# A change to a kernel

A Trainium2 kernel in raw Bass for eight cores. Each change is traced through the code before it is run; then its result is given, and at the end why.

## The inputs

The reference program's inputs, by name, type and shape, before any split over the cores:

~~~text
L0_attn_a_x: float32 [8, 2048, 1024]
L0_attn_a_Wq: float32 [1024, 1024]
L0_attn_a_Wk: float32 [1024, 1024]
L0_attn_a_Wv: float32 [1024, 1024]
L0_attn_b_norm1_w: float32 [1024]
L0_attn_b_Wq: float32 [1024, 1024]
L0_attn_b_Wk: float32 [1024, 1024]
L0_attn_b_Wv: float32 [1024, 1024]
L0_attn_b_beta_w: float32 [1024, 1]
L0_attn_b_beta_b: float32 [1]
L0_attn_b_Wo: float32 [1024, 1024]
L0_attn_b_alpha_logit: float32 [1024]
L0_attn_b_norm2_w: float32 [1024]
L0_attn_b_w_gate: float32 [1024, 2048]
L0_attn_b_w_up: float32 [1024, 2048]
L0_attn_b_w_down: float32 [2048, 1024]
L0_ffn_w_router: float32 [1024]
L0_ffn_W1: float32 [1024, 4096]
L0_ffn_b1: float32 [4096]
L0_ffn_W2: float32 [4096, 1024]
L0_ffn_b2: float32 [1024]
~~~

## The kernel

This version passes the check below. Parts that the changes do not touch are left out, as marked.

~~~python
import numpy as np
import ml_dtypes
from contextlib import ExitStack
import concourse.bass as bass
import concourse.mybir as mybir
from concourse.bass_utils import run_bass_kernel_spmd
F32 = mybir.dt.float32
BF16 = mybir.dt.bfloat16
I32 = mybir.dt.int32
AF = mybir.ActivationFunctionType
ALU = mybir.AluOpType
AX = mybir.AxisListType.X
BF = ml_dtypes.bfloat16
P = 128
B = 8
T = 2048
D = 1024
# ... lines 18 to 21 left out
NT = T // P
ND = D // P
# ... lines 24 to 29 left out
def build_consts():
# ... lines 31 to 35 left out
    ii = np.arange(P)[None, :]
# ... lines 37 to 42 left out
    c['nlater'] = (T - 1 - tok).astype(np.float32)
    c['nident16'] = (-np.eye(P, dtype=np.float32)).astype(BF)
    c['eps_ln'] = np.full((P, 1), 1e-05, dtype=np.float32)
    c['eps_rms'] = np.full((P, 1), 1e-06, dtype=np.float32)
# ... lines 47 to 49 left out
SIGNALS = [
    [('a_wv0', 16), ('ab_xrl0', 64), ('ab_m_dmm', 32)],
    [('a_wv1', 16), ('ab_xrl1', 64), ('ab_m_xadd', 64)],
# ... lines 53 to 70 stand in the diff
    [('a_qev', 16), ('ab_wos', 1)],
    [('a_stat', 32), ('ab_pmm', 64)],
    [('a_coef', 32), ('ab_pev', 64)],
# ... lines 74 to 151 left out
class Mem:
# ... lines 153 to 155 left out
    def sb(self, name, shape, dtype):
        return self.es.enter_context(self.nc.sbuf_tensor(name, list(shape), dtype))
    def ps(self, name, shape, dtype=F32):
        return self.es.enter_context(self.nc.psum_tensor(name, list(shape), dtype))
def build_nc():
# ... lines 161 to 163 left out
    wD = {}
    for nm, shape in [('aWq', [D, D]), ('aWk', [D, D]), ('aWv', [D, D]), ('f_router', [1, D]), ('fW1', [D, FF]), ('fb1', [P, FF // P]), ('fW2', [FF, D]), ('fb2', [1, D]), ('b_n1', [P, D // P]), ('bWq', [D, D]), ('bWk', [D, D]), ('bWv', [D, D]), ('b_betaw', [P, D // P]), ('b_betab', [1, 1]), ('bWo', [D, D]), ('b_alpha', [P, D // P]), ('b_n2', [P, D // P]), ('b_gate', [D, HID]), ('b_up', [D, HID]), ('b_down', [HID, D])]:
        wD[nm] = nc.dram_tensor(nm, shape, F32, kind='ExternalInput').ap()
    cD = {}
    for nm, arr in consts.items():
        dt = BF16 if arr.dtype == BF else F32
        cD[nm] = nc.dram_tensor('c_' + nm, list(arr.shape), dt, kind='ExternalInput').ap()
# ... lines 171 to 178 left out
def emit(b, consts, cD, wD, x_all, out, sel_dram, y_dram):
# ... lines 180 to 188 left out
    def sem(name):
        return handles[name]
    def at(name, count):
        return bases[name] + count
    def total(name):
        return totals[name]
    bc_reg = nc.gpsimd.alloc_register('bc_reg')
    bc2_reg = nc.gpsimd.alloc_register('bc2_reg')
    x_tok = b.sb('x_tok', (P, NT * D), F32)
    cS = {}
    for nm, arr in consts.items():
        dt = BF16 if arr.dtype == BF else F32
        cS[nm] = b.sb('cs_' + nm, arr.shape, dt)
    st = {nm: b.sb('st_' + nm, (P, NT), F32) for nm in ['rstd', 'nmr', 'rstd1']}
    ag2 = b.sb('st_ag2', (P, 2 * NT), F32)
# ... lines 204 to 221 left out
    bn12 = mv[:, 0:12 * NT]
    ab_v8, ab_rec8, ab_sq8 = (dotw[:, k * 2 * NT:(k + 1) * 2 * NT] for k in range(3))
    m_rec, m_score, m_dot, m_a1, m_a2, m_red = (coef[:, k * NT:(k + 1) * NT] for k in range(6))
# ... lines 225 to 244 stand in the diff
    def stage_psum(name):
        es_ps = ExitStack()
        pa = [es_ps.enter_context(nc.psum_tensor(f'{name}_a{i}', [P, 512], F32)) for i in range(6)]
# ... lines 248 to 262 stand in the diff
    def emit_attn_a():
        wv32 = at_kib('wv32', (P, ND * D), F32, 0)
        y_fm = at_kib('y_fm', (P, ND * T), BF16, 0)
        wq16 = at_kib('wq16', (P, ND * D), BF16, 32)
        wk16 = at_kib('wk16', (P, ND * D), BF16, 32)
        ring = at_kib('ring', (P, 2 * NSLOT * D), F32, 48)
        wvd = at_kib('wvd', (P, D), F32, 32)
        s_fm = at_kib('s_fm', (P, 2 * T), F32, 66)
        decay = at_kib('decay', (P, T), F32, 100)
        wvs_bc = at_kib('wvs_bc', (P, D), F32, 112)
        ownln = at_kib('ownln', (P, D), BF16, 116)
        ownfm = at_kib('ownfm', (P, D), BF16, 118)
        y16 = at_kib('y16', (P, D), BF16, 120)
# ... lines 276 to 298 left out
        def attn_a_sync(s):
            for h in range(2):
                s.dma_start(out=wv32[:, 4 * h * D:4 * (h + 1) * D].rearrange('p (k n) -> p k n', k=4),
                            in_=wD['aWv'].rearrange('(k p) n -> p k n', p=P)[:, 4 * h:4 * h + 4, :]).then_inc(sem(f'a_wv{h}'), 16)
            for u in range(NUNIT):
                if u >= NSLOT:
                    old = u - NSLOT
                    s.wait_ge(sem('a_ymm'), at('a_ymm', old + 1))
                    if old % 4 == 0:
                        s.wait_ge(sem('a_ownln'), at('a_ownln', old // 4 + 1))
# ... lines 309 to 313 left out
        def attn_a_gpsimd(g):
            g.reg_mov(bc_reg, T // 2 - 1)
            g.reg_mov(bc2_reg, T - 1)
            for nm in consts:
                g.dma_start(out=cS[nm][:, :], in_=cD[nm]).then_inc(sem('ld_c'), 16)
            g.wait_ge(sem('a_wvmm'), at('a_wvmm', 1))
            g.dma_start(out=wq16[:, :].rearrange('p (k n) -> p k n', k=ND),
                        in_=wD['aWq'].rearrange('(k p) n -> p k n', p=P)).then_inc(sem('a_wq'), 16)
            for gi in range(NGRP):
                g.wait_ge(sem('a_coef'), at('a_coef', gi + 1))
                for j in range(4):
# ... lines 325 to 327 left out
                    g.tensor_scalar(out=diag_of(n), in0=cS['ident32'][:, :], scalar1=coef[:, n:n + 1], scalar2=1.0,
                                    op0=ALU.mult, op1=ALU.mult).then_inc(sem('a_diag'), 1)
            g.wait_ge(sem('a_qmm'), at('a_qmm', NT))
# ... lines 331 to 338 stand in the diff
                tt = c + side * (NT // 2)
                g.wait_ge(sem('a_prod'), at('a_prod', i + 1))
                if i >= 4:
                    g.wait_ge(sem(f'a_xadd{i % 4}'), at(f'a_xadd{i % 4}', 16 * (i // 4)))
                g.dma_start(out=x_tok[:, tt * D:(tt + 1) * D], in_=x_all[0, tt * P:(tt + 1) * P, :],
                            accum_op=ALU.add).then_inc(sem(f'a_xadd{i % 4}'), 16)
                if i == 7:
                    g.dma_start(out=mod_buf[0]['w1'][:, :].rearrange('p (k n) -> p k n', k=ND),
                                in_=wD['fW1'].rearrange('(k p) n -> p k n', p=P)[:, :, 0:D]).then_inc(sem('v0_ldw1'), 16)
                if i == 11:
                    g.dma_start(out=mod_buf[0]['w2'][:, :].rearrange('p (k n) -> p k n', k=ND),
                                in_=wD['fW2'].rearrange('(k p) n -> p k n', p=P)[:, 0:ND, :]).then_inc(sem('v0_ldw2'), 16)
        @blk.scalar
        def attn_a_scalar(s):
            def stats(gi):
# ... lines 354 to 362 left out
                for q, j in enumerate(js):
                    n = 4 * gi + j
                    ii = s.activation(out=scr_s[:, q * D:(q + 1) * D], in_=x_tile(n), func=AF.Square, scale=-1.0 / 32.0,
                                      bias=mv[:, 2 * n:2 * n + 1], accum_out=mv[:, 2 * n + 1:2 * n + 2])
                ii.then_inc(sem('a_stat'), 1)
            def own_norm(tt):
# ... lines 369 to 375 left out
                s.activation(out=ownln[:, :], in_=x_tile(B * tt), func=AF.Identity, scale=orst[:, tt:tt + 1],
                             bias=onmr[:, tt:tt + 1]).then_inc(sem('a_ownln'), 1)
# ... lines 378 to 389 left out
            ii.then_inc(sem('a_wvsum_s'), 1)
# ... lines 391 to 397 left out
            for i in range(NT):
# ... lines 399 to 406 left out
                s.activation(out=scr_s[:, D:2 * D], in_=x_tok[:, tt * D:(tt + 1) * D], func=AF.Square, scale=-1.0 / 32.0,
                             bias=ag2[:, 2 * tt:2 * tt + 1], accum_out=ag2[:, 2 * tt + 1:2 * tt + 2]).then_inc(sem('a_tstat'), 1)
        @blk.tensor
        def attn_a_tensor(t):
# ... lines 411 to 415 left out
            ii.then_inc(sem('a_wvmm'), 1)
# ... lines 417 to 428 left out
            def own_project(tt):
                t.wait_ge(sem('a_ownln'), at('a_ownln', tt + 1))
                if tt >= 1:
                    t.wait_ge(sem('a_ownev'), at('a_ownev', tt))
                for dt in range(ND):
                    ii = t.transpose(out=trq[:, dt * P:(dt + 1) * P], in_=ownln[:, dt * P:(dt + 1) * P],
                                     identity=cS['ident16'][:, :])
# ... lines 436 to 448 left out
            def y_transpose(tt):
# ... lines 450 to 452 left out
                for dt in range(ND):
                    ii = t.transpose(out=try_[:, dt * P:(dt + 1) * P], in_=y16[:, dt * P:(dt + 1) * P],
                                     identity=cS['ident16'][:, :])
# ... lines 456 to 478 left out
        def attn_a_vector(v):
# ... lines 480 to 534 left out
            v.wait_ge(sem('a_wvsum_s'), at('a_wvsum_s', 1))
            v.wait_ge(sem('ld_c'), at('ld_c', total('ld_c')))
# ... lines 537 to 541 left out
            v.wait_ge(sem('a_wvmm'), at('a_wvmm', 1))
# ... lines 543 to 562 left out
            v.memset(decay[:, :], GAMMA)
            v.drain()
            def router_dot(i):
# ... lines 566 to 574 stand in the diff
                v.tensor_tensor_scan(out=sc[:, 1:T], data0=decay[:, 1:T], data1=mps[c % 2][:, 1:T], initial=0.0,
                                     op0=ALU.mult, op1=ALU.add).then_inc(sem('a_scan'), 1)
# ... lines 577 to 579 left out
                for side in range(2):
                    tt = c + side * (NT // 2)
                    v.tensor_tensor(out=x_tok[:, tt * D:(tt + 1) * D], in0=x_tok[:, tt * D:(tt + 1) * D],
                                    in1=sc[:, side::2], op=ALU.mult).then_inc(sem('a_prod'), 1)
# ... lines 584 to 588 left out
    def bn_tile_hook(v, tt):
        v.drain()
        v.bn_stats(bn12[:, 12 * tt:12 * tt + 6], x_tok[:, tt * D:tt * D + 512])
        v.bn_stats(bn12[:, 12 * tt + 6:12 * tt + 12], x_tok[:, tt * D + 512:(tt + 1) * D])
    def emit_mod(inv):
        V = f'v{inv}_'
        NQ4 = FF // D
# ... lines 596 to 601 stand in the diff
        selv = sel_dram.ap()
        xn32 = xn.bitcast(F32)
        xni = xn.bitcast(I32)
        meta_w = xn32[:, :].rearrange('p (tt e) -> p tt e', tt=NT)[:, :, 513]
        meta_i = xni[:, :].rearrange('p (tt e) -> p tt e', tt=NT)[:, :, 512]
        sel_i = sel_tok.bitcast(I32)[:, :].rearrange('p (c e) -> p c e', c=8)[:, :, 512]
        sel_w = sel_tok.bitcast(F32)[:, :].rearrange('p (c e) -> p c e', c=8)[:, :, 513]
        es_ps = ExitStack()
        bc = es_ps.enter_context(nc.psum_tensor(V + 'bc', [P, T], F32))
        rk = es_ps.enter_context(nc.psum_tensor(V + 'rk', [P, 512], F32))
        selps = [es_ps.enter_context(nc.psum_tensor(V + f'selps{i}', [P, D], BF16)) for i in range(2)]
        es_ps.close()
        es_ps = ExitStack()
# ... lines 615 to 618 left out
        def mod_gpsimd(g):
            for tt in range(NT):
                g.wait_ge(sem(V + 'idx'), at(V + 'idx', tt // 4 + 1))
                g.wait_ge(sem(V + 'xn'), at(V + 'xn', tt + 1))
# ... lines 623 to 625 left out
            for q in range(1, NQ4):
                g.wait_ge(sem(V + 'h1mm'), at(V + 'h1mm', 16 * q))
                g.dma_start(out=w1[:, :].rearrange('p (k n) -> p k n', k=ND),
                            in_=wD['fW1'].rearrange('(k p) n -> p k n', p=P)[:, :, q * D:(q + 1) * D]).then_inc(sem(V + 'ldw1'), 16)
                g.wait_ge(sem(V + 'h2mm'), at(V + 'h2mm', 16 * q))
                g.dma_start(out=w2[:, :].rearrange('p (k n) -> p k n', k=ND),
                            in_=wD['fW2'].rearrange('(k p) n -> p k n', p=P)[:, q * ND:(q + 1) * ND, :]).then_inc(sem(V + 'ldw2'), 16)
            if inv == 0:
                g.wait_ge(sem(V + 'h1mm'), at(V + 'h1mm', 64))
                g.dma_start(out=bwk[:, :].rearrange('p (k n) -> p k n', k=ND), in_=wD['bWk'].rearrange('(k p) n -> p k n', p=P)).then_inc(sem('ab_wk_ld'), 16)
# ... lines 636 to 664 left out
            v.reciprocal(out=m_rec[:, :], in_=m_rec[:, :]).then_inc(sem(V + 'inv'), 1)
# ... lines 666 to 687 left out
                ii.then_inc(sem(V + 'cmp'), 1)
# ... lines 689 to 724 left out
        def mod_scalar(s):
            s.wait_ge(sem(V + 'inv'), at(V + 'inv', 1))
# ... lines 727 to 730 left out
            for tt in range(NT):
                s.activation(out=xn[:, tt * SELW:tt * SELW + D], in_=x_tok[:, tt * D:(tt + 1) * D], func=AF.Identity,
                             scale=st['rstd'][:, tt:tt + 1], bias=st['nmr'][:, tt:tt + 1]).then_inc(sem(V + 'xn'), 1)
            for tt in range(NT):
                s.activation(out=x_tok[:, tt * D:(tt + 1) * D], in_=x_tok[:, tt * D:(tt + 1) * D], func=AF.Identity,
                             scale=st['rstd1'][:, tt:tt + 1], bias=st['nmr'][:, tt:tt + 1]).then_inc(sem(V + 'xln'), 1)
            s.wait_ge(sem('ld_fb1'), at('ld_fb1', 16))
            s.wait_ge(sem(V + 'meta'), at(V + 'meta', 1))
            for n in range(64):
# ... lines 740 to 742 left out
                s.activation(out=h1q[:, ft * D + h * 512:ft * D + (h + 1) * 512], in_=h1ps[n % 4][:, :], func=AF.Gelu_apprx_tanh,
                             bias=fb1_s[:, q * 8 + ft:q * 8 + ft + 1]).then_inc(sem(V + 'gelu'), 1)
            for rt in range(8):
                s.wait_ge(sem(V + 'h2ev'), at(V + 'h2ev', 48 + 2 * rt + 2))
                s.activation(out=acc[:, rt * D:(rt + 1) * D], in_=acc[:, rt * D:(rt + 1) * D], func=AF.Identity,
                             scale=w_sel[:, rt:rt + 1]).then_inc(sem(V + 'fin'), 1)
        @blk.tensor
        def mod_tensor(t):
# ... lines 751 to 760 left out
                t.wait_ge(sem(V + 'cmp'), at(V + 'cmp', J + 1))
# ... lines 762 to 767 left out
            for c in range(8):
# ... lines 769 to 771 left out
                for dt in range(ND):
                    ii = t.transpose(out=selps[c % 2][:, dt * P:(dt + 1) * P], in_=sel_tok[:, c * SELW + dt * P:c * SELW + (dt + 1) * P],
                                     identity=cS['ident16'][:, :])
# ... lines 775 to 806 left out
    ab_rstd = bstat[:, 32:48]
    ab_ms = bstat[:, 48:64]
# ... lines 809 to 815 left out
    ab_s1 = yag[:, 48:64]
    ab_e1 = yag[:, 64:80]
    n1w = yag[:, 0:8]
# ... lines 819 to 829 stand in the diff
        v_fm = at_kib('v_fm', (P, ND * T), BF16, 0)
        q_fm = at_kib('q_fm', (P, ND * T), BF16, 0)
        u_tok = at_kib('u_tok', (P, NT * D), BF16, 34)
        h_fm = at_kib('h_fm', (P, ND * T), BF16, 66)
        gq3 = at_kib('gq3', (P, 16384), BF16, 66)
        k_fm = at_kib('k_fm', (P, ND * T), BF16, 98)
        inv_mt = at_kib('inv_mt', (P, NT * P), BF16, 130)
        rot_b = at_kib('rot_b', (P, 2 * D), BF16, 130)
        xt16 = x_tok.bitcast(BF16)
# ... lines 839 to 864 left out
        def fm_sb(buf, sb, dt, lo=0, hi=512):
# ... lines 866 to 893 left out
            return lst[il * n // 4:(il + 1) * n // 4]
        def tile_no(kind, I, j):
# ... lines 896 to 901 stand in the diff
            g.dma_start(out=n1w, in_=wD['b_n1']).then_inc(sem(V + 'vecs'), 16)
            g.dma_start(out=n2w, in_=wD['b_n2']).then_inc(sem(V + 'vecs'), 16)
            g.dma_start(out=alph, in_=wD['b_alpha']).then_inc(sem(V + 'vecs'), 16)
            g.dma_start(out=btw, in_=wD['b_betaw']).then_inc(sem(V + 'vecs'), 16)
            g.dma_start(out=swv_tmp[0:1, 0:1], in_=wD['b_betab']).then_inc(sem(V + 'vecs'), 16)
            g.wait_ge(sem(V + 'hem'), at(V + 'hem', 4))
            g.dma_start(out=bwo.rearrange('p (k n) -> p k n', k=ND), in_=wD['bWo'].rearrange('(k p) n -> p k n', p=P)).then_inc(sem(V + 'wo_ld'), 16)
            g.wait_ge(sem(V + 'hem'), at(V + 'hem', 8))
            g.dma_start(out=bwq.rearrange('p (k n) -> p k n', k=ND), in_=wD['bWq'].rearrange('(k p) n -> p k n', p=P)).then_inc(sem(V + 'wq_ld'), 16)
        @blk.sync
        def attn_b_sync(s):
            s.wait_ge(sem('v0_sadd'), at('v0_sadd', 128))
            xv_ = x_tok[:, :].rearrange('p (tt d) -> p tt d', tt=NT)
# ... lines 915 to 917 left out
            for i in range(NT):
                if i % 4 == 0:
                    if i < 8:
                        s.wait_ge(sem(V + 'pmm'), at(V + 'pmm', 32 * (i // 4 + 1)))
                    else:
                        s.wait_ge(sem(V + 'omm'), at(V + 'omm', i))
                if i >= 4:
                    s.wait_ge(sem(V + 'xl'), at(V + 'xl', i - 3))
                s.dma_start(out=x_tok[:, i * D:(i + 1) * D], in_=y_dram[i * P:(i + 1) * P, :]).then_inc(sem(V + f'xrl{i % 4}'), 16)
        @blk.vector
        def attn_b_vector(v):
# ... lines 929 to 1001 left out
            for g, kind, lev in INV:
# ... lines 1003 to 1008 left out
                                    in1=cS['ident16'][:, :].unsqueeze(1).to_broadcast([P, 4, P]), op=ALU.add).then_inc(sem(V + 'invTe'), 1)
# ... lines 1010 to 1015 left out
                else:
                    v.wait_ge(sem(V + 'invC'), at(V + 'invC', k))
                    v.drain()
                    v.tensor_tensor(out=inv_mt[:, cols], in0=bankC[:, :], in1=inv_mt[:, cols], op=ALU.add).then_inc(sem(V + 'invCe'), 1)
# ... lines 1020 to 1027 left out
            def qk_evict(I, j):
# ... lines 1029 to 1032 left out
                if j >= 4 * I:
                    ii = v.tensor_tensor(out=dst[:, jj * P:(jj + 1) * P], in0=bankQ[:, jj * P:(jj + 1) * P],
                                         in1=cS['mask_jle'][:, :], op=ALU.mult)
# ... lines 1036 to 1039 left out
                ii.then_inc(sem(V + 'tev1'), 1)
            def o_add(i):
                v.wait_ge(sem(V + 'xl'), at(V + 'xl', i + 1))
                v.wait_ge(sem(V + 'omm'), at(V + 'omm', i + 1))
                for h in range(2):
                    lo = i * D + h * 512
# ... lines 1046 to 1051 stand in the diff
            for i in range(NT):
# ... lines 1053 to 1058 stand in the diff
                v.wait_ge(sem(V + 'umm0'), at(V + 'umm0', i + 1))
                v.tensor_copy(u_tok[:, i * D:i * D + 512], w_ps(i, 0)[:, :]).then_inc(sem(V + 'uev0'), 1)
                if i >= 1:
                    o_add(i - 1)
# ... lines 1063 to 1068 stand in the diff
            def norm_sqrt(g):
                s.wait_ge(sem(V + 'rec'), at(V + 'rec', g + 1))
                s.activation(out=ab_sq8[:, 8 * g:8 * g + 8], in_=ab_rec8[:, 8 * g:8 * g + 8], func=AF.Sqrt).then_inc(sem(V + 'sq'), 1)
            def h_tile(tt):
# ... lines 1073 to 1076 left out
                s.activation(out=rot_b[:, tt % 2 * D:(tt % 2 + 1) * D], in_=x_tok[:, tt * D:(tt + 1) * D], func=AF.Identity,
                             scale=asc[:, tt:tt + 1], bias=bsc[:, tt:tt + 1]).then_inc(sem(V + 'hem'), 1)
            def k_evict(n):
                sb, c = divmod(n, ND)
                s.wait_ge(sem(V + 'kmm'), at(V + 'kmm', n + 1))
                s.activation(out=fm_sb(k_fm, sb, c), in_=pj[n % 4][:, :], func=AF.Identity).then_inc(sem(V + 'kev'), 1)
# ... lines 1083 to 1085 left out
            for g in range(4):
                for u in range(8):
# ... lines 1088 to 1090 left out
                    if g == 3 and u == 1:
# ... lines 1092 to 1094 left out
                        s.activation(out=ab_beta[:, :], in_=bank[2][:, 0:NT], func=AF.Sigmoid, bias=ab_bb[:, 0:1]).then_inc(sem(V + 'beta'), 1)
# ... lines 1096 to 1100 left out
            for n in range(64):
                s.wait_ge(sem(V + 'pmm'), at(V + 'pmm', n + 1))
                if n < 32:
                    tt, h = divmod(n, 2)
                    ii = s.activation(out=u_tok[:, tt * D + h * 512:tt * D + (h + 1) * 512], in_=pj[n % 4][:, :], func=AF.Identity,
                                      scale=ab_kn[:, tt:tt + 1])
                else:
                    sb, c = divmod(n - 32, ND)
                    ii = s.activation(out=fm_sb(q_fm, sb, c), in_=pj[n % 4][:, :], func=AF.Identity)
                ii.then_inc(sem(V + 'pev'), 1)
            def g_evict(I, j):
                lo = (max(-1, j - 4 * I) + 1) * P
                n = tile_no('g', I, j)
                s.wait_ge(sem(V + 'tmm0'), at(V + 'tmm0', n + 1))
                s.activation(out=g_tile(I, j)[:, lo:512], in_=bankG[:, lo:512], func=AF.Identity).then_inc(sem(V + 'tev0'), 1)
            for kind, I, j in tiles_of(0):
                if kind == 'g':
                    g_evict(I, j)
            for i in range(NT):
# ... lines 1120 to 1125 stand in the diff
                s.wait_ge(sem(V + 'umm1'), at(V + 'umm1', i + 1))
                s.activation(out=u_tok[:, i * D + 512:(i + 1) * D], in_=w_ps(i, 1)[:, :], func=AF.Identity).then_inc(sem(V + 'uev1'), 1)
                s.wait_ge(sem(V + f'xrl{i % 4}'), at(V + f'xrl{i % 4}', 16 * (i // 4 + 1)))
                s.activation(out=x_tok[:, i * D:(i + 1) * D], in_=x_tok[:, i * D:(i + 1) * D], func=AF.Identity, scale=ab_s1[:, i:i + 1],
                             bias=ab_nb[:, i:i + 1]).then_inc(sem(V + 'xl'), 1)
# ... lines 1131 to 1136 stand in the diff
                t.wait_ge(sem(V + 'hem'), at(V + 'hem', tt + 1))
                if tt >= 2:
                    t.wait_ge(sem(V + 'hev'), at(V + 'hev', tt - 1))
                for dt in range(ND):
                    ii = t.transpose(out=htr[tt % 2][:, dt * P:(dt + 1) * P], in_=rot_b[:, tt % 2 * D + dt * P:tt % 2 * D + (dt + 1) * P],
                                     identity=cS['ident16'][:, :])
# ... lines 1143 to 1241 left out
            def kq_tile(kind, I, j):
# ... lines 1243 to 1245 left out
                lo = (jj + 1) * P if kind == 'g' else max(0, jj) * P
# ... lines 1247 to 1277 left out
            def o_row(i):
# ... lines 1279 to 1281 left out
                t.wait_ge(sem(V + 'tev1'), at(V + 'tev1', tile_no('q', I, 4 * I + 3) + 1))
# ... lines 1283 to 1287 left out
                ii.then_inc(sem(V + 'omm'), 1)
# ... lines 1289 to 1292 left out
            for i in range(NT):
                if i >= 1:
                    w_last(i)
# ... lines 1296 to 1304 stand in the diff
                        t.wait_ge(sem(V + 'tev0'), at(V + 'tev0', tile_no('g', I1, 4 * I1 + 2) + 1))
                        w_first(i + 1)
                        for x in lst[2:]:
                            kq_tile(*x)
                    else:
                        for x in lst[2:]:
                            kq_tile(*x)
                        t.wait_ge(sem(V + 'tev0'), at(V + 'tev0', tile_no('g', I1, 4 * I1 + 2) + 1))
# ... lines 1313 to 1316 left out
    def emit_mlp():
        V = 'ab_'
        NTB = NT // 4
# ... lines 1320 to 1354 stand in the diff
                        fi = gidx * ND + ft
                        v.wait_ge(sem(V + 'm_umm'), at(V + 'm_umm', fi + 1))
                        v.wait_ge(sem(V + 'm_sil'), at(V + 'm_sil', fi + 1))
                        v.drain()
                        ii = v.tensor_tensor(out=prod_t[:, ft * 512:(ft + 1) * 512], in0=psA[2 + ft % 2][:, 0:512], in1=gate_t[:, ft * 512:(ft + 1) * 512], op=ALU.mult)
                        ii.then_inc(sem(V + 'm_pev'), 1)
                    for ttl in range(4):
                        v.wait_ge(sem(V + 'm_dmm'), at(V + 'm_dmm', 4 * gidx + ttl + 1))
                        v.drain()
                        tt = tb * 4 + ttl
                        for nh in range(2):
                            src = psA[4 + ttl % 2][:, 0:512] if nh == 0 else psR[:, ttl % 2 * 512:ttl % 2 * 512 + 512]
# ... lines 1367 to 1411 stand in the diff
                            t.wait_ge(sem(V + 'm_sil'), at(V + 'm_sil', fi - 1))
# ... lines 1413 to 1418 stand in the diff
                            t.wait_ge(sem(V + 'm_pev'), at(V + 'm_pev', fi - 1))
# ... lines 1420 to 1425 stand in the diff
                        if di >= 2:
                            t.wait_ge(sem(V + 'm_xadd'), at(V + 'm_xadd', 2 * (di - 1)))
                        for nh in range(2):
                            dst = psA[4 + ttl % 2][:, 0:512] if nh == 0 else psR[:, ttl % 2 * 512:ttl % 2 * 512 + 512]
# ... lines 1430 to 1433 left out
        def mlp_gpsimd(g):
            def load_gate(fh):
                g.dma_start(out=wg_buf[:, :].rearrange('p (k n) -> p k n', k=ND), in_=wD['b_gate'].rearrange('(k p) n -> p k n', p=P)[:, :, fh * D:(fh + 1) * D]).then_inc(sem(V + f'wg{fh}'), 16)
            def load_up(fh):
                g.dma_start(out=wu_buf[:, :].rearrange('p (k n) -> p k n', k=ND), in_=wD['b_up'].rearrange('(k p) n -> p k n', p=P)[:, :, fh * D:(fh + 1) * D]).then_inc(sem(V + f'wu{fh}'), 16)
            def load_down(fh):
                g.dma_start(out=wd_buf[:, :].rearrange('p (k n) -> p k n', k=ND), in_=wD['b_down'].rearrange('(k p) n -> p k n', p=P)[:, fh * ND:(fh + 1) * ND, :]).then_inc(sem(V + f'wd{fh}'), 16)
            g.wait_ge(sem(V + 'omm'), at(V + 'omm', 12))
            g.wait_ge(sem(V + 'tmm0'), at(V + 'tmm0', total(V + 'tmm0')))
            g.wait_ge(sem(V + 'tmm1'), at(V + 'tmm1', total(V + 'tmm1')))
            load_up(0)
            load_down(0)
# ... lines 1446 to 1455 stand in the diff
            load_up(1)
# ... lines 1457 to 1471 stand in the diff
_CACHE = {}
def kernel(L0_attn_a_x, L0_attn_a_Wq, L0_attn_a_Wk, L0_attn_a_Wv, L0_attn_b_norm1_w, L0_attn_b_Wq, L0_attn_b_Wk, L0_attn_b_Wv, L0_attn_b_beta_w, L0_attn_b_beta_b, L0_attn_b_Wo, L0_attn_b_alpha_logit, L0_attn_b_norm2_w, L0_attn_b_w_gate, L0_attn_b_w_up, L0_attn_b_w_down, L0_ffn_w_router, L0_ffn_W1, L0_ffn_b1, L0_ffn_W2, L0_ffn_b2):
# ... lines 1474 to 1482 left out
    for c in range(B):
        m = dict(common)
# ... lines 1485 to 1488 left out
~~~

## The check

Each version is built for the chip and then run in the instruction-level simulator with its race detector on. The run must end, and the outputs must be finite and agree with the reference within bounds. A version can fail by a data race, a semaphore race, a deadlock, NaN or inf, wrong values, a read of memory that it has not written, or a refusal by the build. The simulator fills memory that was never written with NaN and refuses most reads of bytes that still belong to an earlier tile.

## Change 1, to the kernel above

~~~diff
--- before.py
+++ after.py
@@ -53,18 +53,19 @@
     [('a_wq', 16), ('ab_vecs', 80), ('ab_wg0', 16)],
     [('a_wk', 16), ('ab_wv_ld', 16), ('ab_wu0', 16)],
     [('a_wvsum_v', 1), ('ab_xrl2', 64), ('ab_m_sil', 64)],
-    [('a_wvsum_s', 1), ('ab_xrl3', 64), ('ab_m_hem', 16)],
+    [('a_wvsum_s', 1), ('ab_xrl3', 64)],
+    [('ab_m_hem', 16)],
     [('a_wvdiag', 1), ('ab_asig', 1), ('ab_m_htr', 16)],
-    [('a_wvmm', 1), ('ab_hem', 16), ('ab_m_hev', 32)],
-    [('a_ld0', 128), ('ab_htr', 16), ('ab_m_rstd', 1)],
-    [('a_ld1', 128), ('ab_hev', 16), ('ab_m_ms', 1)],
+    [('a_wvmm', 1), ('ab_hem', 16), ('ab_m_hev', 16)],
+    [('a_ld0', 128), ('ab_htr', 16), ('ab_m_rstd', 5)],
+    [('a_ld1', 128), ('ab_hev', 16), ('ab_m_ms', 5)],
     [('a_ld2', 128), ('ab_bmm', 1), ('ab_m_gmm', 64)],
     [('a_ld3', 128), ('ab_bbv', 1), ('ab_m_umm', 64)],
     [('a_ld4', 128), ('ab_beta', 1), ('ab_m_pev', 64)],
-    [('a_ld5', 128), ('ab_vmm', 8), ('ab_wgs0', 1)],
-    [('a_ld6', 128), ('ab_vscan', 8), ('ab_wgs1', 1)],
-    [('a_ld7', 128), ('ab_kmm', 32), ('ab_wus0', 1)],
-    [('a_ownln', 16), ('ab_kev', 32), ('ab_wus1', 1)],
+    [('a_ld5', 128), ('ab_vmm', 8)],
+    [('a_ld6', 128), ('ab_vscan', 8)],
+    [('a_ld7', 128), ('ab_kmm', 32)],
+    [('a_ownln', 16), ('ab_kev', 32)],
     [('a_owntr', 16), ('ab_dgmm', 4)],
     [('a_ownev', 16), ('ab_ssv', 1)],
     [('a_qmm', 16), ('ab_P0', 1)],
@@ -225,20 +226,20 @@
     arena = (nc.sbuf_base + 31) // 32 * 32
     def at_kib(name, shape, dtype, kib):
         return nc.alloc_sbuf_tensor_at(name, list(shape), dtype, offset=arena + int(kib * 1024))
-    xfm16 = at_kib('xln_fm', (P, ND * T), BF16, 32)
+    xfm16 = at_kib('xln_fm', (P, ND * T), BF16, 98)
     wg_buf = at_kib('wg_buf', (P, ND * D), BF16, 66)
     xb16 = at_kib('gate_prod', (P, 8192), BF16, 82)
-    wu_buf = at_kib('wu_buf', (P, ND * D), BF16, 98)
+    wu_buf = at_kib('wu_buf', (P, ND * D), BF16, 16)
     wd_buf = at_kib('wd_buf', (P, ND * D), BF16, 0)
-    rot_ = at_kib('rot', (P, 2 * D), BF16, 116)
-    xln_rot = [rot_[:, 0:D], rot_[:, D:2 * D]]
     dot_scr = at_kib('dot_scr', (P, 2 * D), BF16, 116)
-    r_bc = at_kib('r_bc', (P, D), F32, 120)
-    b2_bc = at_kib('b2_bc', (P, D), F32, 124)
+    m_rot = [at_kib('m_rot0', (P, D), BF16, 32), at_kib('m_rot1', (P, D), BF16, 134.25)]
+    dot_scrs = [[dot_scr[:, 0:D], dot_scr[:, D:2 * D]], [m_rot[0][:, :], m_rot[1][:, :]]]
+    r_bcs = [at_kib('r_bc', (P, D), F32, 120), at_kib('r_bc1', (P, D), F32, 130.25)]
+    b2_bcs = [at_kib('b2_bc', (P, D), F32, 124), at_kib('b2_bc1', (P, D), F32, 84)]
     bwk = at_kib('bwk', (P, ND * D), BF16, 34)
     bwv = at_kib('bwv', (P, ND * D), BF16, 50)
     MOD_AT = [dict(xn=0, acc=0, sel_fm=34, w1=50, sel_tok=66, h1q=66, w2=84, sdg=100, cmp=108),
-              dict(xn=32, acc=32, sel_fm=81, w1=16, sel_tok=64.25, h1q=64.25, w2=98, sdg=0, cmp=8)]
+              dict(xn=98, acc=98, sel_fm=0, w1=34, sel_tok=66, h1q=66, w2=50, sdg=16, cmp=24)]
     MOD_SHAPE = dict(xn=((P, NT * SELW), BF16), acc=((P, 8 * D), F32), sel_fm=((P, ND * D), BF16), w1=((P, ND * D), BF16),
                      sel_tok=((P, 8 * SELW), BF16), h1q=((P, 8 * D), BF16), w2=((P, ND * D), BF16), sdg=((P, T), F32), cmp=((P, 2 * T), BF16))
     mod_buf = [{nm: at_kib(f'm{inv}_{nm}', MOD_SHAPE[nm][0], MOD_SHAPE[nm][1], kib) for nm, kib in MOD_AT[inv].items()} for inv in range(2)]
@@ -248,15 +249,15 @@
         pr = es_ps.enter_context(nc.psum_tensor(f'{name}_r', [P, 1024], F32))
         es_ps.close()
         return pa, pr
-    def center_router(v):
+    def center_router(v, r_bc):
         v.tensor_reduce(out=m_red[:, 0:1], in_=r_bc[:, :], axis=AX, op=ALU.add)
         v.drain()
         v.tensor_scalar(out=m_red[:, 0:1], in0=m_red[:, 0:1], scalar1=-1.0 / D, scalar2=None, op0=ALU.mult)
         v.drain()
         v.tensor_scalar(out=r_bc[:, :], in0=r_bc[:, :], scalar1=m_red[:, 0:1], scalar2=None, op0=ALU.add)
         v.drain()
-    def router_dot_tile(v, tt, i):
-        v.scalar_tensor_tensor(out=dot_scr[:, i % 2 * D:(i % 2 + 1) * D], in0=x_tok[:, tt * D:(tt + 1) * D], scalar=1.0, in1=r_bc[:, :],
+    def router_dot_tile(v, inv, tt, i):
+        v.scalar_tensor_tensor(out=dot_scrs[inv][i % 2], in0=x_tok[:, tt * D:(tt + 1) * D], scalar=1.0, in1=r_bcs[inv][:, :],
                                op0=ALU.mult, op1=ALU.mult, accum_out=m_dot[:, tt:tt + 1])
         if i % 2 == 1:
             v.drain()
@@ -331,8 +332,8 @@
             g.dma_start(out=wk16[:, :].rearrange('p (k n) -> p k n', k=ND),
                         in_=wD['aWk'].rearrange('(k p) n -> p k n', p=P)).then_inc(sem('a_wk'), 16)
             g.wait_ge(sem('a_ytr'), at('a_ytr', NT))
-            g.dma_start(out=r_bc[:, :], in_=wD['f_router'][0, :].partition_broadcast(P)).then_inc(sem('v0_ldr'), 16)
-            g.dma_start(out=b2_bc[:, :], in_=wD['fb2'][0, :].partition_broadcast(P)).then_inc(sem('v0_ldb2'), 16)
+            g.dma_start(out=r_bcs[0][:, :], in_=wD['f_router'][0, :].partition_broadcast(P)).then_inc(sem('v0_ldr'), 16)
+            g.dma_start(out=b2_bcs[0][:, :], in_=wD['fb2'][0, :].partition_broadcast(P)).then_inc(sem('v0_ldb2'), 16)
             g.dma_start(out=fb1_s[:, :], in_=wD['fb1']).then_inc(sem('ld_fb1'), 16)
             for i in range(NT):
                 c, side = divmod(i, 2)
@@ -566,9 +567,9 @@
                 c, side = divmod(i, 2)
                 tt = c + side * (NT // 2)
                 v.wait_ge(sem(f'a_xadd{i % 4}'), at(f'a_xadd{i % 4}', 16 * (i // 4 + 1)))
-                router_dot_tile(v, tt, i)
+                router_dot_tile(v, 0, tt, i)
             v.wait_ge(sem('v0_ldr'), at('v0_ldr', 16))
-            center_router(v)
+            center_router(v, r_bcs[0])
             for c in range(ND):
                 sc = s_fm[:, (c % 2) * T:(c % 2 + 1) * T]
                 v.wait_ge(sem('a_mmm'), at('a_mmm', c + 1))
@@ -596,6 +597,7 @@
         L = mod_buf[inv]
         xn, acc, sel_fm, sel_tok, h1q, w1, w2 = (L[k] for k in ('xn', 'acc', 'sel_fm', 'sel_tok', 'h1q', 'w1', 'w2'))
         sdg, cmp_ = L['sdg'], L['cmp']
+        b2_bc = b2_bcs[inv]
         mean_f = -32.0 if inv == 0 else -1.0
         dst = y_dram if inv == 0 else out
         dst_ap = y_dram.ap() if inv == 0 else out
@@ -819,11 +821,43 @@
     n2w = yag[:, 8:16]
     alph = yag[:, 16:24]
     btw = yag[:, 24:32]
-    def scale_rows_by(v, buf, gcol, nblk, width, done):
-        for dt in range(nblk):
-            ii = v.tensor_scalar(out=buf[:, dt * width:(dt + 1) * width], in0=buf[:, dt * width:(dt + 1) * width], scalar1=gcol[:, dt:dt + 1], scalar2=None, op0=ALU.mult)
+    es_mtr = ExitStack()
+    es_mtr.enter_context(nc.psum_tensor('ab_mpad', [P, T], F32))
+    mtr = [es_mtr.enter_context(nc.psum_tensor(f'ab_mtr{i}', [P, D], BF16)) for i in range(2)]
+    es_mtr.close()
+    def m_group_sums(v, lo, hi):
         v.drain()
-        v.tensor_copy(buf[0:1, 0:1], buf[0:1, 0:1]).then_inc(sem(done), 1)
+        for tt in range(lo, hi):
+            v.bn_aggr(ag2[:, 2 * tt:2 * tt + 2], bn12[:, 12 * tt:12 * tt + 12])
+        v.drain()
+        v.tensor_tensor(out=ab_ms[:, lo:hi], in0=ag2[:, 2 * lo:2 * hi:2], in1=ag2[:, 2 * lo:2 * hi:2], op=ALU.mult)
+        v.drain()
+        v.scalar_tensor_tensor(out=ab_ms[:, lo:hi], in0=ag2[:, 2 * lo + 1:2 * hi:2], scalar=1e-06, in1=ab_ms[:, lo:hi],
+                               op0=ALU.add, op1=ALU.add)
+        v.drain()
+        v.reciprocal(out=ab_ms[:, lo:hi], in_=ab_ms[:, lo:hi]).then_inc(sem('ab_m_ms'), 1)
+    def m_group_root(s, lo, hi):
+        s.wait_ge(sem('ab_m_ms'), at('ab_m_ms', (8, 12, 14, 15, 16).index(hi) + 1))
+        s.activation(out=ab_rstd[:, lo:hi], in_=ab_ms[:, lo:hi], func=AF.Sqrt).then_inc(sem('ab_m_rstd'), 1)
+        s.drain()
+    def m_normalize(s, tt):
+        if tt >= 2:
+            s.wait_ge(sem('ab_m_htr'), at('ab_m_htr', tt - 1))
+        s.activation(out=m_rot[tt % 2][:, :], in_=x_tok[:, tt * D:(tt + 1) * D], func=AF.Identity,
+                     scale=ab_rstd[:, tt:tt + 1]).then_inc(sem('ab_m_hem'), 1)
+    def m_transpose(t, tt):
+        t.wait_ge(sem('ab_m_hem'), at('ab_m_hem', tt + 1))
+        if tt >= 2:
+            t.wait_ge(sem('ab_m_hev'), at('ab_m_hev', tt - 1))
+        for dt in range(ND):
+            ii = t.transpose(out=mtr[tt % 2][:, dt * P:(dt + 1) * P], in_=m_rot[tt % 2][:, dt * P:(dt + 1) * P],
+                             identity=cS['ident16'][:, :])
+        ii.then_inc(sem('ab_m_htr'), 1)
+    def m_evict(v, tt):
+        v.wait_ge(sem('ab_m_htr'), at('ab_m_htr', tt + 1))
+        v.tensor_tensor(out=xfm16[:, :].rearrange('p (dt t) -> p dt t', dt=ND)[:, :, tt * P:(tt + 1) * P],
+                        in0=mtr[tt % 2][:, :].rearrange('p (dt t) -> p dt t', dt=ND),
+                        in1=n2w.unsqueeze(2).to_broadcast([P, ND, P]), op=ALU.mult).then_inc(sem('ab_m_hev'), 1)
     def emit_attnb():
         V = 'ab_'
         NSB = 4
@@ -896,6 +930,8 @@
             if kind == 'g':
                 return sum(4 * k + 3 for k in range(I)) + j
             return sum(4 * k + 4 for k in range(I)) + j
+        M_TILES = {12: ((), (0, 1)), 13: ((2, 3), (4, 5)), 14: ((6, 7), (8, 9)), 15: ((10, 11), (12, 13))}
+        M_GROUP = {7: (0, 8), 11: (8, 12), 13: (12, 14), 14: (14, 15), 15: (15, 16)}
         INV = [(g, kind, lev) for g in range(4) for kind, lev in [('T', 0)] + [x for lev in range(1, 7) for x in (('A', lev), ('C', lev))]]
         @blk.gpsimd
         def attn_b_gpsimd(g):
@@ -1046,6 +1082,8 @@
                     ii = v.tensor_tensor(out=x_tok[:, lo:lo + 512], in0=o_ps[h][:, :], in1=x_tok[:, lo:lo + 512], op=ALU.add)
                 ii.then_inc(sem(V + 'oev'), 1)
                 bn_tile_hook(v, i)
+                if i in M_GROUP:
+                    m_group_sums(v, *M_GROUP[i])
             for kind, I, j in tiles_of(0):
                 if kind == 'q':
                     qk_evict(I, j)
@@ -1053,6 +1091,8 @@
                 v.wait_ge(sem(V + 'wmm0'), at(V + 'wmm0', i + 1))
                 v.tensor_copy(u_tok[:, i * D:i * D + 512], w_ps(i, 0)[:, :]).then_inc(sem(V + 'wev0'), 1)
                 lst = row_tiles(i)
+                for tt in M_TILES.get(i, ((), ()))[0]:
+                    m_evict(v, tt)
                 for kind, I, j in lst[0:2]:
                     if kind == 'q':
                         qk_evict(I, j)
@@ -1063,6 +1103,8 @@
                 for kind, I, j in lst[2:]:
                     if kind == 'q':
                         qk_evict(I, j)
+                for tt in M_TILES.get(i, ((), ()))[1]:
+                    m_evict(v, tt)
             o_add(NT - 1)
         @blk.scalar
         def attn_b_scalar(s):
@@ -1120,6 +1162,10 @@
                 s.wait_ge(sem(V + 'wmm1'), at(V + 'wmm1', i + 1))
                 s.activation(out=u_tok[:, i * D + 512:(i + 1) * D], in_=w_ps(i, 1)[:, :], func=AF.Identity).then_inc(sem(V + 'wev1'), 1)
                 lst = row_tiles(i)
+                if i - 2 in M_GROUP:
+                    m_group_root(s, *M_GROUP[i - 2])
+                for tt in M_TILES.get(i, ((), ()))[1]:
+                    m_normalize(s, tt)
                 for kind, I, j in lst[0:2]:
                     if kind == 'g':
                         g_evict(I, j)
@@ -1131,6 +1177,8 @@
                 for kind, I, j in lst[2:]:
                     if kind == 'g':
                         g_evict(I, j)
+                for tt in M_TILES.get(i + 1, ((), ()))[0]:
+                    m_normalize(s, tt)
         @blk.tensor
         def attn_b_tensor(t):
             def h_transpose(tt):
@@ -1296,9 +1344,16 @@
                 lst = row_tiles(i)
                 for x in lst[0:2]:
                     kq_tile(*x)
+                for tt in M_TILES.get(i, ((), ()))[0]:
+                    m_transpose(t, tt)
                 if i >= 1:
                     o_row(i - 1)
                 u_solve(i)
+                if i == 12:
+                    t.wait_ge(sem(V + 'tev0'), at(V + 'tev0', total(V + 'tev0')))
+                    t.wait_ge(sem(V + 'tev1'), at(V + 'tev1', total(V + 'tev1')))
+                for tt in M_TILES.get(i, ((), ()))[1]:
+                    m_transpose(t, tt)
                 if i + 1 < NT:
                     I1 = (i + 1) // 4
                     if i + 1 < 4 or (i + 1) % 4:
@@ -1320,35 +1375,18 @@
         psA, psR = stage_psum('mlp')
         @blk.vector
         def mlp_vector(v):
-            v.drain()
-            for tt in range(NT):
-                ii = v.bn_aggr(ag2[:, 2 * tt:2 * tt + 2], bn12[:, 12 * tt:12 * tt + 12])
-            v.drain()
-            v.tensor_tensor(out=ab_ms[:, :], in0=ag2[:, 0::2], in1=ag2[:, 0::2], op=ALU.mult)
-            v.drain()
-            v.tensor_tensor(out=ab_ms[:, :], in0=ab_ms[:, :], in1=ag2[:, 1::2], op=ALU.add).then_inc(sem(V + 'm_ms'), 1)
-            hfm = xfm16[:, :].rearrange('p (dt t) -> p dt t', dt=ND)
-            for tt in range(NT):
-                v.wait_ge(sem(V + 'm_htr'), at(V + 'm_htr', tt + 1))
-                for h in range(2):
-                    v.tensor_copy(hfm[:, 4 * h:4 * h + 4, tt * P:(tt + 1) * P], psA[4 + h][:, 0:512].rearrange('p (dt t) -> p dt t', dt=4)).then_inc(sem(V + 'm_hev'), 1)
+            for tt in range(14, NT):
+                m_evict(v, tt)
             def block_stats(tb):
                 for tt in range(4 * tb, 4 * tb + 4):
                     v.wait_ge(sem(V + f'pk{tt % 4}'), at(V + f'pk{tt % 4}', 16 * (tt // 4 + 1)))
                     v.bn_stats(bn12[:, 12 * tt:12 * tt + 6], x_tok[:, tt * D:tt * D + 512])
                     v.bn_stats(bn12[:, 12 * tt + 6:12 * tt + 12], x_tok[:, tt * D + 512:(tt + 1) * D])
-                    router_dot_tile(v, tt, tt)
+                    router_dot_tile(v, 1, tt, tt)
                 v.drain()
                 for tt in range(4 * tb, 4 * tb + 4):
                     v.bn_aggr(ag2[:, 2 * tt:2 * tt + 2], bn12[:, 12 * tt:12 * tt + 12])
             for fh in range(2):
-                v.wait_ge(sem(V + f'wg{fh}'), at(V + f'wg{fh}', 16))
-                if fh == 0:
-                    v.wait_ge(sem(V + 'm_hev'), at(V + 'm_hev', 2 * NT))
-                v.drain()
-                scale_rows_by(v, wg_buf, n2w, ND, D, V + f'wgs{fh}')
-                v.wait_ge(sem(V + f'wu{fh}'), at(V + f'wu{fh}', 16))
-                scale_rows_by(v, wu_buf, n2w, ND, D, V + f'wus{fh}')
                 for tb in range(NTB):
                     gidx = fh * NTB + tb
                     for ft in range(ND):
@@ -1367,45 +1405,34 @@
                             v.tensor_tensor(out=x_tok[:, tt * D + nh * 512:tt * D + (nh + 1) * 512], in0=src, in1=x_tok[:, tt * D + nh * 512:tt * D + (nh + 1) * 512], op=ALU.add).then_inc(sem(V + 'm_xadd'), 1)
                     if fh == 1 and tb == 0:
                         v.wait_ge(sem('v1_ldr'), at('v1_ldr', 16))
-                        center_router(v)
+                        center_router(v, r_bcs[1])
                     if fh == 1 and tb >= 1:
                         block_stats(tb - 1)
             block_stats(NTB - 1)
         @blk.scalar
         def mlp_scalar(s):
-            s.wait_ge(sem(V + 'm_ms'), at(V + 'm_ms', total(V + 'm_ms')))
-            s.activation(out=ab_rstd[:, :], in_=ab_ms[:, :], func=AF.Ln, bias=cS['eps_rms'][:, :])
-            s.drain()
-            s.activation(out=ab_rstd[:, :], in_=ab_rstd[:, :], func=AF.Exp, scale=-0.5).then_inc(sem(V + 'm_rstd'), 1)
-            s.drain()
-            for tt in range(NT):
-                if tt >= 2:
-                    s.wait_ge(sem(V + 'm_hev'), at(V + 'm_hev', 2 * (tt - 1)))
-                s.activation(out=xln_rot[tt % 2], in_=x_tok[:, tt * D:(tt + 1) * D], func=AF.Identity, scale=ab_rstd[:, tt:tt + 1]).then_inc(sem(V + 'm_hem'), 1)
+            m_group_root(s, 14, 15)
+            m_normalize(s, 14)
             for fh in range(2):
                 for tb in range(NTB):
                     gidx = fh * NTB + tb
                     for ft in range(ND):
                         fi = gidx * ND + ft
+                        if fi == 4:
+                            m_group_root(s, 15, 16)
+                            m_normalize(s, 15)
                         s.wait_ge(sem(V + 'm_gmm'), at(V + 'm_gmm', fi + 1))
                         s.drain()
                         ii = s.activation(out=gate_t[:, ft * 512:(ft + 1) * 512], in_=psA[ft % 2][:, 0:512], func=AF.Silu)
                         ii.then_inc(sem(V + 'm_sil'), 1)
         @blk.tensor
         def mlp_tensor(t):
-            for tt in range(NT):
-                t.wait_ge(sem(V + 'm_hem'), at(V + 'm_hem', tt + 1))
-                if tt >= 1:
-                    t.wait_ge(sem(V + 'm_hev'), at(V + 'm_hev', 2 * tt))
-                for dt in range(ND):
-                    ii = t.matmul(psA[4 + dt // 4][:, dt % 4 * P:(dt % 4 + 1) * P], lhsT=xln_rot[tt % 2][:, dt * P:(dt + 1) * P], rhs=cS['ident16'][:, :], start=True, stop=True)
-                ii.then_inc(sem(V + 'm_htr'), 1)
             for fh in range(2):
-                t.wait_ge(sem(V + f'wgs{fh}'), at(V + f'wgs{fh}', 1))
-                t.wait_ge(sem(V + f'wus{fh}'), at(V + f'wus{fh}', 1))
-                t.wait_ge(sem(V + f'wd{fh}'), at(V + f'wd{fh}', 16))
+                t.wait_ge(sem(V + f'wg{fh}'), at(V + f'wg{fh}', 16))
                 for tb in range(NTB):
                     gidx = fh * NTB + tb
+                    if fh == 0:
+                        t.wait_ge(sem(V + 'm_hev'), at(V + 'm_hev', 4 * tb + 4))
                     for ft in range(ND):
                         fi = gidx * ND + ft
                         if fi >= 2:
@@ -1413,6 +1440,11 @@
                         for dt in range(ND):
                             ii = t.matmul(psA[ft % 2][:, 0:512], lhsT=wg_buf[:, dt * D + ft * P:dt * D + (ft + 1) * P], rhs=xfm16[:, dt * T + tb * 512:dt * T + (tb + 1) * 512], start=dt == 0, stop=dt == ND - 1)
                         ii.then_inc(sem(V + 'm_gmm'), 1)
+                    if gidx == 0:
+                        for tt in range(14, NT):
+                            m_transpose(t, tt)
+                    if tb == 0:
+                        t.wait_ge(sem(V + f'wu{fh}'), at(V + f'wu{fh}', 16))
                     for ft in range(ND):
                         fi = gidx * ND + ft
                         if fi >= 2:
@@ -1420,6 +1452,10 @@
                         for dt in range(ND):
                             ii = t.matmul(psA[2 + ft % 2][:, 0:512], lhsT=wu_buf[:, dt * D + ft * P:dt * D + (ft + 1) * P], rhs=xfm16[:, dt * T + tb * 512:dt * T + (tb + 1) * 512], start=dt == 0, stop=dt == ND - 1)
                         ii.then_inc(sem(V + 'm_umm'), 1)
+                    if tb == 0:
+                        t.wait_ge(sem(V + f'wd{fh}'), at(V + f'wd{fh}', 16))
+                    if gidx == 0:
+                        t.wait_ge(sem(V + 'm_hev'), at(V + 'm_hev', NT))
                     t.wait_ge(sem(V + 'm_pev'), at(V + 'm_pev', gidx * ND + ND))
                     for ttl in range(4):
                         di = 4 * gidx + ttl
@@ -1446,10 +1482,12 @@
             g.wait_ge(sem(V + 'wmm0'), at(V + 'wmm0', NT))
             g.wait_ge(sem(V + 'wmm1'), at(V + 'wmm1', NT))
             load_gate(0)
-            g.dma_start(out=r_bc[:, :], in_=wD['f_router'][0, :].partition_broadcast(P)).then_inc(sem('v1_ldr'), 16)
-            g.dma_start(out=b2_bc[:, :], in_=wD['fb2'][0, :].partition_broadcast(P)).then_inc(sem('v1_ldb2'), 16)
+            g.wait_ge(sem(V + 'omm'), at(V + 'omm', NT))
+            g.dma_start(out=r_bcs[1][:, :], in_=wD['f_router'][0, :].partition_broadcast(P)).then_inc(sem('v1_ldr'), 16)
             g.dma_start(out=mod_buf[1]['w1'][:, :].rearrange('p (k n) -> p k n', k=ND),
                         in_=wD['fW1'].rearrange('(k p) n -> p k n', p=P)[:, :, 0:D]).then_inc(sem('v1_ldw1'), 16)
+            g.dma_start(out=mod_buf[1]['w2'][:, :].rearrange('p (k n) -> p k n', k=ND),
+                        in_=wD['fW2'].rearrange('(k p) n -> p k n', p=P)[:, 0:ND, :]).then_inc(sem('v1_ldw2'), 16)
             g.wait_ge(sem(V + 'm_gmm'), at(V + 'm_gmm', 8 * NTB))
             load_gate(1)
             g.wait_ge(sem(V + 'm_umm'), at(V + 'm_umm', 8 * NTB))
@@ -1457,15 +1495,12 @@
             g.wait_ge(sem(V + 'm_dmm'), at(V + 'm_dmm', 4 * NTB))
             load_down(1)
             for tt in range(NT):
-                if tt == 12:
-                    g.wait_ge(sem(V + 'm_umm'), at(V + 'm_umm', 16 * NTB))
-                    g.dma_start(out=mod_buf[1]['w2'][:, :].rearrange('p (k n) -> p k n', k=ND),
-                                in_=wD['fW2'].rearrange('(k p) n -> p k n', p=P)[:, 0:ND, :]).then_inc(sem('v1_ldw2'), 16)
                 g.wait_ge(sem(V + 'm_xadd'), at(V + 'm_xadd', 2 * (NT + tt + 1)))
                 if tt >= 4:
                     g.wait_ge(sem(V + f'pk{tt % 4}'), at(V + f'pk{tt % 4}', 16 * (tt // 4)))
                 g.dma_start(out=x_tok[:, tt * D:(tt + 1) * D], in_=y_dram[tt * P:(tt + 1) * P, :],
                             accum_op=ALU.add).then_inc(sem(V + f'pk{tt % 4}'), 16)
+            g.dma_start(out=b2_bcs[1][:, :], in_=wD['fb2'][0, :].partition_broadcast(P)).then_inc(sem('v1_ldb2'), 16)
     emit_attnb()
     emit_mlp()
     emit_mod(1)
~~~

### Trace

1. The diff, in order.
- SIGNALS: `ab_m_hem` gets its own row, `ab_m_hev` becomes 16, `ab_m_rstd` and `ab_m_ms` become 5, and the wgs/wus signals go.
- Arena: `xfm16` to 98, `wu_buf` to 16, `m_rot` at 32 and 134.25, `r_bcs[1]` at 130.25, `b2_bcs[1]` at 84, new MOD_AT[1].
- Router helpers and `emit_mod` take the per-call buffers.
- New helpers `m_group_sums`, `m_group_root`, `m_normalize`, `m_transpose`, `m_evict`, with `mtr` in PSUM.
- Attention B calls these in rows 7 to 15. The MLP keeps tiles 14 and 15 and loses its weight scaling.
- GPSIMD: `r_bcs[1]`, w1 and w2 load after `omm` NT, and `b2` loads last.

2. Signals. Increments of `m_hem`: 16 calls of `m_normalize` (0–13 in attention B, 14 and 15 in the MLP). `m_htr` 16, `m_hev` 16. `m_ms`: five M_GROUP entries, so 5; `m_rstd` 5. Does sharing break, since they now start inside attention B? `m_hem` no longer shares with `xrl3`, whose DMAs are still running then. `m_hev` follows `hem`, `m_ms` follows `hev`, and `m_htr` follows `asig`; all belong to the projection phase, before row 7. Totals agree with the table. The row that carries `v1_ldw2` is left out.

3. Arena bytes. `xfm16` is 8*2048*2 = 32 KiB, 98–130, exactly `k_fm`. `wu_buf` 16–32 is the upper half of `q_fm`. `m_rot[0]` 32–34 lies between `q_fm` (ends at 32) and `u_tok` (starts at 34). `m_rot[1]` is 134.25–136.25 and `r_bcs[1]` 130.25–134.25, which crosses `inv_mt`/`rot_b` (130–134). With SELW 1028, as the 32-bit columns 512 and 513 suggest, `xn` of call 1 ends at 130.125, below 130.25. The peak named here grows by about 2.25 KiB; the whole SBUF total cannot be formed.

4. Does `m_evict` write `xfm16` while `k_fm` is still read? The first transposes stand at row 12 behind `t.wait_ge(sem(V + 'tev0'), ... total` and the same for `tev1`. Every kq tile is then evicted, so every matmul on `k_fm` has finished; `m_evict` waits on `m_htr` after that. Tiles run for I up to 3, one row block ahead, so none should remain in rows 12–15, although part of `row_tiles` is left out. Closed by the two total waits.

5. `load_up(0)` into 16–32 stands after `tmm0` and `tmm1` totals, the wait already covering `wd_buf` over the other half of `q_fm`. w1 (34–50) and w2 (50–66) overwrite `u_tok`; `r_bcs[1]` overwrites `inv_mt`. All three come after `omm` NT. The Trainium skill states matmuls complete in program order, so o_row(15) done means every earlier solve is done.

6. Rows by hand. Vector: o_add(7) runs in row 8, then sums (0,8) give `m_ms` 1. Scalar row 9 has i-2 = 7 and waits for 1. Row 12: scalar normalizes 0 and 1; tensor transposes them at the row's end; vector evicts after o_add(11), which gives `m_ms` 2. End of row 12: scalar normalizes 2 (`m_htr` 1) and 3 (`m_htr` 2). Row 13: tensor transposes 2 and 3 (`m_hev` 1 and 2); scalar takes root (8,12) at `m_ms` 2, then normalizes 4 and 5 at `m_htr` 3 and 4. Row 15: root (12,14) waits for `m_ms` 3, given by o_add(13) in row 14; tiles 12 and 13 wait for `m_htr` 11 and 12, given by the first transposes of row 15. No cycle appears.

7. MLP order. Could tile 15 hang? Scalar normalizes 14 at `m_ms` 4 and, before silu fi 4, takes root (15,16) at `m_ms` 5, given by o_add(15), which needs only `omm` 16 and `xl` 16. Tensor's gate fi 5 waits for `m_sil` 4, and fi 6 for 5, which scalar gives only after it has passed that point. Transposes of 14 and 15 follow the eight gates; vector evicts both before its first product. Gate block 0 needs `m_hev` 4, block 3 needs 16. The chain ends.

8. Buffer rotation. `mtr[tt%2]` is rewritten after `m_hev` tt-1, which counts the eviction of tt-2; `m_rot[tt%2]` after `m_htr` tt-1. Both are exact.

9. PSUM in the MLP. `ab_mpad` is [P, 2048] fp32, banks 0–3, so `mtr` is banks 4 and 5, equal to psA[4] and psA[5]. Down products write them after `m_hev` NT. The removed block also held tensor back until o_add(15) had finished. Gates 0–5 can now run in banks 0 and 1 while vector reads `o_ps`. Is `o_ps` there? Its declaration is left out. Up products (banks 2 and 3) and down products (6, 7) come after tile 15's transpose, hence after o_add(15), so only banks 0, 1, 4 and 5 matter. The tev total waits before the first transpose suit `mtr` over bankG and bankQ. With `w_ps` double-buffered there would be four banks for it, two for G/Q and two for `o_ps`. No printed line contradicts that.

10. Values. `ab_ms` = mean² + var + 1e-6, reciprocal, then Sqrt: the same 1/rms as the removed Ln and Exp pair. The slices `2*lo+1:2*hi:2` give hi-lo elements. Drains separate dependent vector steps, and `s.drain()` follows each root before the scale pointer is read. `m_evict` multiplies row p of block dt by `n2w[p, dt]`, which equals scaling the gate and up rows by the same factor; it has one PSUM input. The transpose is bf16 in and bf16 out, as the input-dtype rule wants. `n2w` already survived to the MLP in the earlier code.

11. Late buffers. `b2_bcs[1]` at 84–88 lies in `gate_prod`. GPSIMD has waited for `m_xadd` 64, so the last down product and every gate read are over. Dots of call 1 write `m_rot`, after vector waited for `m_htr` 16. `sel_tok` ends near 82.06, `cmp` ends at 32; both are free by then.

12. Weighing. No fault is certain on the printed lines. The riskiest new access is `xfm16` over `k_fm`, closed by the tev totals at row 12. What is left is the hidden bank of `o_ps` against gate banks 0 and 1, hidden users of 134–136.25 KiB and of `ag2`/`bstat`, and the sharing of `v1_ldw2`. The forecast is a pass; a data race is the likeliest failure.

Verdict before the run: it passes the check (chance of passing: 72 in 100).

### Result

The version passed the check. It also gave the right result on a Trainium2 chip.

## Why change 1 passed

A near version failed with a semaphore race:

~~~text
SemaphoreRace: PE (I-9676) waits for semaphore $105 a_wvsum_s >= 66, which can be met by Activation (I-6532) (incremented it to 50), Activation (I-6533) (incremented it to 51), SP (I-5409) (incremented it to 67) and also by Activation (I-6532) (incremented it to 50), SP (I-5409) (incremented it to 67): on hardware the wait may pass after either.
~~~

From that version to this one:

~~~diff
--- before.py
+++ after.py
@@ -54,5 +54,6 @@
     [('a_wk', 16), ('ab_wv_ld', 16), ('ab_wu0', 16)],
     [('a_wvsum_v', 1), ('ab_xrl2', 64), ('ab_m_sil', 64)],
-    [('a_wvsum_s', 1), ('ab_xrl3', 64), ('ab_m_hem', 16)],
+    [('a_wvsum_s', 1), ('ab_xrl3', 64)],
+    [('ab_m_hem', 16)],
     [('a_wvdiag', 1), ('ab_asig', 1), ('ab_m_htr', 16)],
     [('a_wvmm', 1), ('ab_hem', 16), ('ab_m_hev', 16)],
~~~

The place that broke in the near version is the semaphore that `m_normalize` now raises from inside attention B. Rows 12 to 15 issue `.then_inc(sem('ab_m_hem'), 1)` while sync is still reloading tiles with `.then_inc(sem(V + f'xrl{i % 4}'), 16)`. The row `[('ab_m_hem', 16)]` gives the new counts a semaphore of their own.

In the near version `ab_m_hem` followed `ab_xrl3` on the row of `a_wvsum_s`. With 1 for `a_wvsum_s` and 64 for `ab_xrl3`, `ab_m_hem` starts at 65, so `>= 66` is PE's wait for tile 0. The message says SP took the count to 67 from Activation's 51: that is one DMA's 16, likely the last `xrl3` reload (tile 15). Scalar had already added two, likely tiles 0 and 1. So 1 + 48 + 2 + 16 = 67, and the wait passes with either one or both of scalar's increments counted, together with the DMA. In the old order the MLP normalized only after all of attention B, when all four `xrl3` DMAs had been waited for; the move into row 12 removed that order.

The rule behind the message: a wait fails when an increment that it did not count is ordered neither after the wait nor after the increments that it counted, and the wait's value can also be met with it before all of those have landed. The chip pass concerns only the separated version; the near version on a chip is not run.

The trace in hindsight. The forecast was right. Step 2 decided it: "`m_hem` no longer shares with `xrl3`, whose DMAs are still running then" is exactly the near version's fault.

Step 6 is right at "Row 15: root (12,14)" with "given by o_add(13) in row 14". Its own rule, i-2 in M_GROUP, puts that root there since 15-2 = 13, and o_add(13) does run in row 14, so the numbers recount correctly. Step 1 has one slip, "rows 7 to 15": the first call is `m_group_sums` from `o_add(7)`, which runs in row 8, as step 6 says, and `o_add(15)` runs after the last row.

Steps 3, 4, 9 and 12 rest partly on left-out lines: SELW, `row_tiles`, the bank of `o_ps`, the `v1_ldw2` row. Step 9's layout for `w_ps`, G/Q and `o_ps` is a guess. The result settles these doubts for this build: no race or bank conflict was reported.

To carry over. When work is moved earlier into a phase, recheck every signal it raises against the signals sharing its semaphore: an earlier sharer's DMAs may still be adding counts.
